# A change to a kernel

A Trainium2 kernel in Tile. Each change is traced through the code before it is run; then its result is given, and at the end why.

## The inputs

The reference program's inputs, by name, type and shape:

~~~text
x: float32 [6250, 160]
src: int32 [200000]
dst: int32 [200000]
edge_attr_10: float32 [200000, 10]
edge_attr_4: float32 [200000, 4]
edge_attr_64: float32 [200000, 64]
node_vec1: float32 [6250, 1]
node_vec1_n2: float32 [6250, 1]
node_vec1_n3: float32 [6250, 1]
L0_gnn_Ws_sc_a: float32 [64, 64]
L0_gnn_Wv_sc_a: float32 [32, 32]
L0_gnn_Ws_sc_c: float32 [64, 64]
L0_gnn_Wv_sc_c: float32 [32, 32]
L0_gnn_Ws_l1_a: float32 [64, 64]
L0_gnn_Wv_l1_a: float32 [32, 32]
L0_gnn_Ws_l1_c: float32 [64, 64]
L0_gnn_Wv_l1_c: float32 [32, 32]
L0_gnn_W_fc1: float32 [10, 100]
L0_gnn_W_fc2: float32 [100, 192]
L0_gnn_Ws_l2_a: float32 [96, 96]
L0_gnn_Wv_l2_a: float32 [96, 96]
L0_gnn_Ws_l2_c: float32 [96, 96]
L0_gnn_Wv_l2_c: float32 [96, 96]
L0_gnn_Ws_l3: float32 [96, 64]
L0_gnn_Wv_l3: float32 [96, 32]
L1_gnn_lin1_ws: float32 [64, 64]
L1_gnn_lin1_wv: float32 [32, 32]
L1_gnn_fc_w1: float32 [64, 64]
L1_gnn_fc_w2: float32 [64, 224]
L1_gnn_sc_ws: float32 [64, 96]
L1_gnn_sc_wv: float32 [32, 32]
L1_gnn_lin2_ws: float32 [96, 96]
L1_gnn_lin2_wv: float32 [128, 32]
~~~

## The kernel

This version passes the check below.

~~~python
import math
from contextlib import ExitStack
import concourse.bass as bass
import concourse.tile as tile
from concourse import mybir
from concourse.masks import make_identity
from concourse._compat import with_exitstack
F32 = mybir.dt.float32
I32 = mybir.dt.int32
AF = mybir.ActivationFunctionType
OP = mybir.AluOpType
AX = mybir.AxisListType
ET = mybir.EngineType
P = 128
N = 6250
E = 200000
S, V = 64, 32
D = S + 3 * V
NB = (N + P - 1) // P
NT = (E + P - 1) // P
W = 32
TMIN, TMAX = 3, 12
NP = NB * P + W
CH = 48
EC = 8
BG = 4
ZERO = 8
ROWS = P * NB + P
EPS = 1e-5
C_S = math.sin(math.pi / 8.0)
C_X = math.cos(math.pi / 8.0)
def plan():
    groups, t = [], 0
    while t < NT:
        n = TMAX
        while n > TMIN:
            u = (t + n) / NT
            if 8 * n * u + u * math.sqrt(P * n) / 4 <= W - 1.4:
                break
            n -= 1
        n = min(n, NT - t)
        groups.append((t, n))
        t += n
    return groups
GROUPS = plan()
NG = len(GROUPS)
def ready():
    after = []
    for b in range(NB - 1):
        u = math.sqrt(P * (b + 1) / N)
        e = E * u + 4.5 * math.sqrt(E * u * (1 - u)) + 64
        after.append(next((g for g, (t, _) in enumerate(GROUPS) if t * P >= e), NG))
    return after + [NG]
READY = ready()
def zeroed(g):
    b = ZERO + 4 + (GROUPS[g][0] + GROUPS[g][1] - 1) // 4
    return NP if b >= NB else b * P
def rows_of(b):
    return min(P, N - b * P)
def edges_of(t):
    return min(P, E - t * P)
@with_exitstack
def kernel_body(ctx: ExitStack, tc: tile.TileContext, a, out):
    nc = tc.nc
    const = ctx.enter_context(tc.tile_pool(name="const", bufs=1))
    prologue = ExitStack()
    pre = prologue.enter_context(tc.tile_pool(name="pre", bufs=1))
    work = prologue.enter_context(tc.tile_pool(name="first", bufs=2))
    psum = ctx.enter_context(tc.tile_pool(name="psum", bufs=2, space=bass.MemoryType.PSUM))
    dram = ctx.enter_context(tc.tile_pool(name="dram", bufs=1, space=bass.MemoryType.DRAM))
    pair = [psum.tile([P, 512], F32, name=f"pair{k}", bufs=1) for k in range(2)]
    tail_n, tail_e = N - (NB - 1) * P, E - (NT - 1) * P
    table = [dram.tile([N, D], F32, name=f"table{i}") for i in range(2)]
    xmid = dram.tile([N, D], F32, name="xmid")
    xown = dram.tile([N, D], F32, name="xown")
    SLOTS = (448, 640)
    acc = [dram.tile([ROWS, SLOTS[i]], F32, name=f"acc{i}") for i in range(2)]
    sm = const.tile([P, 4, NP], F32, name="sm")
    sr = const.tile([P, NP], F32, name="sr")
    def zero(b):
        c = slice(b * P, b * P + P if b < NB - 1 else NP)
        nc.vector.memset(sm[:, :, c], 0.0)
        nc.vector.memset(sr[:, c], 0.0)
    pinned = [True]
    def matmul(*args, **kw):
        r = nc.tensor.matmul(*args, **kw)
        if pinned[0]:
            tc.keep_in_program_order(r)
    def transpose(*args):
        r = nc.tensor.transpose(*args)
        if pinned[0]:
            tc.keep_in_program_order(r)
    chunks = [range(b, min(b + BG, NB - 1)) for b in range(0, NB - 1, BG)] + [range(NB - 1, NB)]
    xs = []
    for bs in chunks:
        x = work.tile([P, BG, D], F32, name="xg", bufs=len(chunks))
        if bs[0] < NB - 1:
            nc.sync.dma_start(x, a["x_main"][:, bs[0]:bs[-1] + 1, :])
        else:
            nc.sync.dma_start(x[:tail_n, 0, :], a["x_tail"])
        xs.append(x)
    first = (const.tile([P, CH, 1], I32, name="src0"), const.tile([P, CH, 4], F32, name="ea0"))
    nc.sync.dma_start(first[0], a["src_main"][:, :CH, :])
    nc.sync.dma_start(first[1], a["ea_main"][:, :CH, :])
    def spread(t, s, v, n, q):
        nc.vector.memset(t, 0.0)
        q.dma_start(t[0:S, 0:n], a[s])
        for k in range(2):
            q.dma_start(t[S + k * V:S + k * V + V, n + k * V:n + k * V + V], a[v])
    l1 = pre.tile([P, 2, P], F32, name="l1")
    l1z = pre.tile([P, 2, V], F32, name="l1z")
    spread(l1[:, 0], "Ws_l1_a", "Wv_l1_a", S, nc.scalar)
    spread(l1[:, 1], "Ws_l1_c", "Wv_l1_c", S, nc.scalar)
    ident = const.tile([P, P], F32, name="ident")
    make_identity(nc, ident)
    for j, (k, q) in enumerate((("a", nc.scalar), ("c", nc.gpsimd))):
        for r in range(0, P, V):
            q.dma_start(l1z[r:r + V, j, :], a[f"Wv_l1_{k}"])
    nv = const.tile([P, NB, 3], F32, name="nv")
    nc.gpsimd.dma_start(nv[:, :NB - 1, :], a["nv_main"])
    nc.gpsimd.dma_start(nv[:tail_n, NB - 1, :], a["nv_tail"])
    fold = const.tile([P, W], F32, name="fold")
    nc.vector.tensor_reduce(fold, ident.rearrange("p (c w) -> p w c", w=W), AX.X, OP.add)
    rest = [const.tile([P, P], F32, name=f"rest{k}") for k in range(3)]
    for t in rest:
        nc.vector.memset(t, 0.0)
    iota = const.tile([P, W], F32, name="iota")
    nc.gpsimd.iota(iota, pattern=[[1, W]], base=0, channel_multiplier=0,
                   allow_small_or_imprecise_dtypes=True)
    d = a["dst"]
    base = const.tile([1, NG], I32, name="base")
    segments, g0 = [], 0
    while g0 < NG:
        g1 = g0
        while g1 < NG and GROUPS[g1][1] == GROUPS[g0][1]:
            g1 += 1
        segments.append((g0, g1))
        g0 = g1
    for g0, g1 in segments:
        t0, n = GROUPS[g0]
        nc.gpsimd.dma_start(base[:, g0:g1], bass.AP(tensor=d.tensor, offset=d.offset + t0 * P,
                                                    ap=[[0, 1], [n * P, g1 - g0]]))
    raw = pre.tile([P, NT], I32, name="raw")
    nc.gpsimd.memset(raw[:, NT - 1:], 0)
    nc.gpsimd.dma_start(raw[:, :NT - 1], a["dst_main"][:, :, 0])
    nc.gpsimd.dma_start(raw[:tail_e, NT - 1:], a["dst_tail"])
    fc1 = [const.tile([P, 100], F32, name="fc1_0"), const.tile([P, P], F32, name="fc1_1")]
    for t in fc1:
        nc.gpsimd.memset(t, 0.0)
    nc.gpsimd.dma_start(fc1[0][0:10], a["W_fc1"])
    fc2 = [const.tile([100, 192], F32, name="fc2_0"), const.tile([P, 224], F32, name="fc2_1")]
    for c0, at, n in ((64, 0, 64), (0, 64, 64), (128, 128, 64)):
        nc.gpsimd.dma_start(fc2[0][:, at:at + n], a["W_fc2"][:, c0:c0 + n])
    w23 = pre.tile([96, 480], F32, name="w23")
    at = 0
    for k, n in (("Ws_l2_a_t", 96), ("Ws_l2_c_t", 96), ("Ws_l3", S),
                 ("Wv_l2_a_t", 96), ("Wv_l2_c_t", 96), ("Wv_l3", V)):
        nc.gpsimd.dma_start(w23[:, at:at + n], a[k])
        at += n
    rm0 = const.tile([96, 4, 2, S + V], F32, name="rm0")
    rr0 = const.tile([64, 2, 2 * V], F32, name="rr0")
    rm1 = const.tile([P, 4, 192], F32, name="rm1")
    rr1 = const.tile([P, 192], F32, name="rr1")
    for t in (rm0, rr0, rm1, rr1):
        nc.gpsimd.memset(t, 0.0)
    limits = pre.tile([1, 2, NG], F32, name="limits")
    nc.gpsimd.memset(limits[:, 0], 0.0)
    for b, g in enumerate(READY):
        if g < NG:
            nc.gpsimd.memset(limits[:, 0, g:min(READY[b + 1], NG)], float(P * (b + 1)))
    g0 = 0
    while g0 < NG:
        g1 = g0
        while g1 < NG and zeroed(g1) == zeroed(g0):
            g1 += 1
        nc.gpsimd.memset(limits[:, 1, g0:g1], float(zeroed(g0) - W))
        g0 = g1
    eps = const.tile([P, 1], F32, name="eps")
    nc.gpsimd.memset(eps, EPS)
    def turn_nodes(bs, x):
        m, n = len(bs), rows_of(bs[0])
        p = psum.tile([P, 512], F32, name="pw", bufs=3)
        for j in range(m):
            transpose(p[:, j * P:j * P + n], x[:n, j, 0:P], ident[:n, :n])
        last = work.tile([P, BG * V], F32, name="xz")
        nc.vector.tensor_copy(last[:n, :m * V].rearrange("p (j d) -> p j d", d=V), x[:n, 0:m, P:D])
        z = pair[0][:, 0:P]
        transpose(z[:m * V, :n], last[:n, :m * V], ident[:n, :n])
        xt = work.tile([P, BG * P], F32, name="xt", bufs=2)
        zt = work.tile([P, P], F32, name="zt", bufs=2)
        w = (m - 1) * P + n
        if (bs[0] // BG) % 2:
            nc.scalar.activation(xt[:, :w], p[:, :w], AF.Copy)
        else:
            nc.vector.tensor_copy(xt[:, :w], p[:, :w])
        nc.scalar.activation(zt[:m * V, :n], z[:m * V, :n], AF.Copy)
        return xt, zt
    def send_nodes(bs, xt, zt):
        n = rows_of(bs[0])
        rows = work.tile([P, BG, D], F32, name="rg", bufs=2)
        qs = []
        for j in range(len(bs)):
            tag, k = (("pg", 2), ("pn", 1), ("pg", 2), (None, 0))[j]
            p = psum.tile([P, 512], F32, name=tag, bufs=k) if tag else pair[1]
            q = p[:n, :2 * D].rearrange("p (w d) -> p w d", w=2)
            matmul(q[:, :, 0:P], xt[:, j * P:j * P + n], l1, start=True, stop=True)
            qs.append(q)
        for j, q in enumerate(qs):
            v = slice(j * V, j * V + V)
            matmul(q[:, :, P:D], zt[v, :n], l1z[v], start=True, stop=True,
                   tile_position=(j * V, 0))
        for j, (b, q) in enumerate(zip(bs, qs)):
            t = rows[:n, j, :]
            nc.scalar.activation(t, q[:, 0, :], AF.Copy, scale=nv[:n, b, 0:1])
            nc.vector.scalar_tensor_tensor(t, q[:, 1, :], nv[:n, b, 1:2], t,
                                           op0=OP.mult, op1=OP.add)
        if n == P:
            nc.sync.dma_start(
                table[0][bs[0] * P:(bs[-1] + 1) * P, :].rearrange("(j p) d -> p j d", p=P),
                rows[:, :len(bs), :])
        else:
            nc.sync.dma_start(table[0][bs[0] * P:N, :], rows[:n, 0, :])
    ones = pre.tile([1, P], F32, name="ones")
    nc.vector.memset(ones, 1.0)
    off = const.tile([P, NT], F32, name="off")
    flag = const.tile([1, 1], I32, name="flag")
    over = pre.tile([P, 1], F32, name="over")
    tops = pre.tile([1, 2], F32, name="tops")
    def check():
        basef = pre.tile([1, NG], F32, name="basef")
        nc.vector.tensor_copy(basef, base)
        nc.vector.tensor_copy(off, raw)
        p = psum.tile([P, 512], F32, name="pw", bufs=3)
        matmul(p[:, :NG], ones, basef, start=True, stop=True)
        for g0, g1 in segments:
            t0, n = GROUPS[g0]
            m = g1 - g0
            o = off[:, t0:t0 + m * n].rearrange("p (g t) -> p g t", t=n)
            nc.vector.tensor_tensor(o, o, p[:, g0:g1, None].to_broadcast([P, m, n]), OP.subtract)
        nc.vector.memset(off[tail_e:, NT - 1:], 0.0)
        ends = pre.tile([P, 2], F32, name="ends")
        nc.vector.tensor_reduce(ends[:, 0:1], off, AX.X, OP.max)
        nc.vector.tensor_reduce(ends[:, 1:2], off, AX.X, OP.min)
        nc.vector.tensor_scalar(ends[:, 0:1], ends[:, 0:1], float(W - 1), None, op0=OP.subtract)
        nc.vector.scalar_tensor_tensor(over, ends[:, 1:2], -1.0, ends[:, 0:1],
                                       op0=OP.mult, op1=OP.max)
        nc.vector.tensor_tensor(limits[:, 0], limits[:, 0], basef, OP.subtract)
        nc.vector.tensor_tensor(limits[:, 1], basef, limits[:, 1], OP.subtract)
        nc.vector.tensor_reduce(tops[:, 1:2], limits, AX.XY, OP.max)
    def checked():
        p = pair[0]
        transpose(p[:1, :P], over, ident)
        nc.vector.tensor_reduce(tops[:, 0:1], p[:1, :P], AX.X, OP.max)
        top = pre.tile([1, 1], F32, name="top")
        nc.vector.tensor_reduce(top, tops, AX.X, OP.max)
        nc.vector.tensor_scalar(flag, top, 0.0, None, op0=OP.is_le)
    previous = None
    for c, (bs, x) in enumerate(zip(chunks, xs)):
        now = bs, turn_nodes(bs, x)
        if previous:
            send_nodes(previous[0], *previous[1])
        previous = now
        if c == 5:
            check()
    send_nodes(previous[0], *previous[1])
    checked()
    r2, r3 = 1.0 / math.sqrt(2.0), 1.0 / math.sqrt(3.0)
    nc.vector.tensor_scalar(fc2[0][:, 160:], fc2[0][:, 160:], r3, None, op0=OP.mult)
    for b in range(ZERO):
        zero(b)
    wsc = [const.tile([P, 2, P], F32, name="wsc"), const.tile([V, 2, V], F32, name="wscz")]
    for j, k in enumerate("ac"):
        spread(wsc[0][:, j], f"Ws_sc_{k}", f"Wv_sc_{k}", S, nc.sync)
        nc.sync.dma_start(wsc[1][:, j], a[f"Wv_sc_{k}"])
    who = [const.tile([P, 288], F32, name="who"), const.tile([V, 2 * V], F32, name="whoz")]
    spread(who[0][:, 0:P], "lin1_ws", "lin1_wv", S, nc.sync)
    spread(who[0][:, P:], "sc_ws", "sc_wv", 96, nc.sync)
    nc.sync.dma_start(who[1][:, 0:V], a["lin1_wv"])
    nc.sync.dma_start(who[1][:, V:], a["sc_wv"])
    r32 = 1.0 / math.sqrt(32.0)
    for o, f in ((who[0][:S], 0.125), (who[0][S:], r32), (who[1], r32)):
        nc.vector.tensor_scalar(o, o, f, None, op0=OP.mult)
    own = const.tile([P, NB, 2], F32, name="own")
    gets = const.tile([P, NB, 2], F32, name="gets")
    half = const.tile([P, NB, 1], F32, name="half")
    for n, bs in ((P, slice(0, NB - 1)), (tail_n, slice(NB - 1, NB))):
        nc.vector.tensor_scalar(own[:n, bs], nv[:n, bs, 0:2], C_S, None, op0=OP.mult)
        nc.vector.tensor_scalar(half[:n, bs], nv[:n, bs, 0:1], 0.5, None, op0=OP.mult)
        m = bs.stop - bs.start
        nc.vector.scalar_tensor_tensor(
            gets[:n, bs], nv[:n, bs, 0:2], C_X / 4.0, nv[:n, bs, 2:3].to_broadcast([n, m, 2]),
            op0=OP.mult, op1=OP.mult)
    p = psum.tile([P, 512], F32, name="pw", bufs=3)
    q = p[:96, :192].rearrange("p (j d) -> p j d", j=2)
    for j in range(2):
        for o, w, m in ((q[:, j, 0:S], w23[:, j * 96:j * 96 + 96], w23[:, 192:256]),
                        (q[:, j, S:], w23[:, 256 + j * 96:352 + j * 96], w23[:, 448:480])):
            matmul(o, w, m, start=True, stop=True)
        for k in range(2):
            matmul(p[k * V:k * V + V, 192 + j * V:224 + j * V],
                   w23[:, 320 + j * 96:352 + j * 96], w23[:, 448:480], start=True, stop=True,
                   tile_position=(0, k * V))
    nc.vector.tensor_copy(rm0[0:64, 0, :, 0:S], q[0:64, :, 0:S])
    nc.vector.tensor_copy(rm0[64:96, 0, :, S:], q[64:96, :, S:])
    for c, at_c, at_d in ((1, (32, 64), 0), (2, (0, 64), 32), (3, (0, 32), 64)):
        for k, r in enumerate(at_c):
            nc.vector.tensor_copy(rm0[r:r + 32, c, :, S:], q[32 * k:32 * k + 32, :, S:])
        nc.vector.tensor_copy(rm0[at_d:at_d + 32, c, :, 0:S], q[64:96, :, 0:S])
    for k in range(2):
        nc.vector.tensor_copy(
            rr0[k * V:k * V + V, :, k * V:k * V + V],
            p[k * V:k * V + V, 192:256].rearrange("p (j d) -> p j d", j=2))
    nc.sync.dma_start(fc1[0][64:74], a["W_fc1"])
    nc.sync.dma_start(fc1[1][:64, :64], a["fc_w1"])
    nc.sync.dma_start(fc1[1][64:, 64:], a["fc_w1"])
    for r in (0, 64):
        for c0, at, n in ((64, 0, 64), (0, 64, 64), (128, 128, 96)):
            nc.sync.dma_start(fc2[1][r:r + 64, at:at + n], a["fc_w2"][:, c0:c0 + n])
    for at, n, f in ((0, 160, 0.125), (160, 32, r3 / 8), (192, 32, r2 / 8)):
        nc.vector.tensor_scalar(fc2[1][:, at:at + n], fc2[1][:, at:at + n], f, None, op0=OP.mult)
    vx, vy, vz = (slice(96 + c * V, 96 + (c + 1) * V) for c in range(3))
    ss = slice(0, 96)
    l2s, l2v = a["lin2_ws"], a["lin2_wv"]
    A0, A1, C0, C1, B, Dd, F = (l2s[0:32], l2s[32:64], l2v[0:32], l2v[32:64], l2v[64:96], l2s[64:96],
                                l2v[96:128])
    rows = (((B, vx), (A0, ss), (B, vy), (A1, ss), (B, vz)),
            ((C0, vx), (F, vz), (C1, vx), (Dd, ss), (F, vy)),
            ((F, vz), (C0, vy), (C1, vy), (F, vx), (Dd, ss)),
            ((F, vy), (Dd, ss), (C0, vz), (F, vx), (C1, vz)))
    pieces = []
    for c, parts in enumerate(rows):
        pieces += [(rm1[32 * k:32 * k + 32, c, v], w) for k, (w, v) in enumerate(parts[:4])]
        pieces.append((rr1[32 * c:32 * c + 32, parts[4][1]], parts[4][0]))
    for o, i in pieces:
        nc.sync.dma_start(o, i)
    fs, fv = 0.25 / math.sqrt(96.0), 0.25 / math.sqrt(128.0)
    for o, f in ((rm1[:, :, 0:96], fs), (rm1[:, :, 96:], fv), (rr1[:, 0:96], fs),
                 (rr1[:, 96:], fv), (rm1[32:64, 1, vz], -1.0), (rm1[96:128, 2, vx], -1.0),
                 (rm1[0:32, 3, vy], -1.0)):
        nc.vector.tensor_scalar(o, o, f, None, op0=OP.mult)
    prologue.close()
    def turned(x, work, tag, bufs):
        n = x.shape[0]
        p = psum.tile([P, 512], F32, name=tag, bufs=bufs)
        transpose(p[:, 0:n], x[:, 0:P], ident[:n, :n])
        transpose(p[:V, P:P + n], x[:, P:D], ident[:n, :n])
        xt = work.tile([P, 2, P], F32, name="xt")
        nc.scalar.activation(xt[:, 0, :n], p[:, 0:n], AF.Copy)
        nc.scalar.activation(xt[:V, 1, :n], p[:V, P:P + n], AF.Copy)
        return xt
    def mixed(xt, n, w, tag, bufs):
        p = psum.tile([P, 512], F32, name=tag, bufs=bufs)
        q = p[:n, :2 * D].rearrange("p (w d) -> p w d", w=2)
        matmul(q[:, :, 0:P], xt[:, 0, :n], w[0], start=True, stop=True)
        matmul(q[:, :, P:D], xt[:V, 1, :n], w[1], start=True, stop=True)
        return q
    def normed(y, mv):
        n = y.shape[0]
        nc.vector.bn_stats(mv[:n, 2:8], y)
        nc.vector.bn_aggr(mv[:n, 0:2], mv[:n, 2:8])
        nc.scalar.activation(mv[:n, 1:2], mv[:n, 1:2], AF.Sqrt, bias=eps[:n])
        nc.vector.reciprocal(mv[:n, 1:2], mv[:n, 1:2])
        nc.vector.tensor_scalar(y, y, mv[:n, 0:1], mv[:n, 1:2], op0=OP.subtract, op1=OP.mult)
    owned = set()
    def own_nodes(b, work):
        n = rows_of(b)
        rows = slice(b * P, b * P + n)
        (fetch, self_part, self_mix), _ = second_nodes(b, work, False, "ne")
        def store():
            nc.scalar.dma_start(xown[rows, :], self_mix()[:n])
            owned.add(b)
        return [fetch, self_part, store]
    def second_nodes(b, work, clear, name="nx"):
        n = rows_of(b)
        rows = slice(b * P, b * P + n)
        st = {}
        def fetch():
            x = st["x"] = work.tile([P, D], F32, name=name, bufs=4 if name == "nx" else 1)
            if b in owned:
                nc.sync.dma_start(x[:n], xown[rows, :])
            else:
                nc.sync.dma_start(x[:n], a["x_main"][:, b, :] if b < NB - 1 else a["x_tail"])
        def self_part():
            st["xs"] = turned(st["x"][:n], work, "pn", 1)
        def self_mix():
            x = st["x"]
            q = mixed(st["xs"], n, wsc, "pn", 1)
            for k in range(2):
                nc.vector.scalar_tensor_tensor(x[:n], q[:, k, :], own[:n, b, k:k + 1], x[:n],
                                               op0=OP.mult, op1=OP.add)
            return x
        def summed():
            p = psum.tile([P, 512], F32, name="pn", bufs=1)
            q = p[:n, :2 * D].rearrange("p (w d) -> p w d", w=2)
            for c in range(4):
                l = sm[:96, c, rows]
                if c < 2:
                    matmul(q[:, :, 0:S + V], l, rm0[:, c], start=(c == 0), stop=False)
                else:
                    v = S + (c - 1) * V
                    matmul(q[:, :, 0:S], l, rm0[:, c, :, 0:S], start=False, stop=False)
                    matmul(q[:, :, v:v + V], l, rm0[:, c, :, S:], start=False, stop=False)
            matmul(q[:, :, S + V:D], sr[:64, rows], rr0, start=False, stop=True)
            y = st["x"][:n]
            for k in range(2):
                nc.vector.scalar_tensor_tensor(y, q[:, k, :], gets[:n, b, k:k + 1], y,
                                               op0=OP.mult, op1=OP.add)
            mv = work.tile([P, 8], F32, name="mv")
            normed(y, mv)
        def turn():
            st["xt"] = turned(st["x"][:n], work, "pn", 1)
        def mix():
            xt = st["xt"]
            p = psum.tile([P, 512], F32, name="pn", bufs=1)
            matmul(p[:n, 0:P], xt[:, 0, :n], who[0][:, :P], start=True, stop=True)
            matmul(p[:n, P:D], xt[:V, 1, :n], who[1][:, :V], start=True, stop=True)
            r = work.tile([P, D], F32, name="nr")
            nc.scalar.activation(r[:n], p[:n, 0:D], AF.Copy, scale=nv[:n, b, 0:1])
            nc.scalar.dma_start(table[1][rows, :], r[:n])
            nc.scalar.dma_start(xmid[rows, :], st["x"][:n])
            if clear:
                nc.vector.memset(sm[:, :, b * P:b * P + P], 0.0)
                nc.vector.memset(sr[:, b * P:b * P + P], 0.0)
        return [fetch] + [self_part, self_mix] * (b not in owned), [summed, turn, mix]
    def last_nodes(b, work, clear):
        n = rows_of(b)
        rows = slice(b * P, b * P + n)
        st = {}
        def fetch():
            x = st["x"] = work.tile([P, D], F32, name="nx", bufs=4)
            nc.sync.dma_start(x[:n], xmid[rows, :])
        def self_part():
            st["xs"] = turned(st["x"][:n], work, "pn", 1)
        def self_mix():
            xt = st["xs"]
            p = psum.tile([P, 512], F32, name="pn", bufs=1)
            matmul(p[:n, 0:160], xt[:, 0, :n], who[0][:, P:], start=True, stop=True)
            matmul(p[:n, 160:192], xt[:V, 1, :n], who[1][:, V:], start=True, stop=True)
            o = st["o"] = work.tile([P, 192], F32, name="no", bufs=4)
            nc.scalar.activation(o[:n], p[:n, 0:192], AF.Copy)
        def summed():
            x, o = st["x"][:n], st["o"][:n]
            p = psum.tile([P, 512], F32, name="pn", bufs=1)
            q = p[:n, :192]
            matmul(q, sr[:, rows], rr1, start=True, stop=False)
            matmul(q[:, 0:160], sm[:, 0, rows], rm1[:, 0, 0:160], start=False, stop=False)
            for c in (1, 2, 3):
                v = slice(96 if c == 2 else 0, 192)
                matmul(q[:, v], sm[:, c, rows], rm1[:, c, v], start=False, stop=(c == 3))
            nc.vector.tensor_tensor(o, q, o, OP.add)
            f = nv[:n, b, 0:1]
            y = work.tile([P, D], F32, name="nr")
            nc.scalar.activation(y[:n, 0:S], o[:, 0:S], AF.Silu, scale=f)
            gate = work.tile([P, V], F32, name="gate")
            nc.scalar.activation(gate[:n], o[:, S:96], AF.Tanh, scale=half[:n, b])
            nc.vector.tensor_scalar(gate[:n], gate[:n], 1.0, half[:n, b], op0=OP.add, op1=OP.mult)
            nc.vector.tensor_tensor(
                y[:n, S:D].rearrange("p (c d) -> p c d", c=3),
                o[:, 96:192].rearrange("p (c d) -> p c d", c=3),
                gate[:n, None, :].to_broadcast([n, 3, V]), OP.mult)
            nc.vector.tensor_tensor(x, y[:n], x, OP.add)
            mv = work.tile([P, 8], F32, name="mv")
            normed(x, mv)
            nc.scalar.dma_start(out[rows, :], x)
        return [fetch, self_part, self_mix], [summed]
    def windows(i, loads, work, inputs_of):
        nw = (192, 224)[i]
        scalar = lambda w, place: (w, V, 0, 2, place, 2)
        vector = lambda w, place, step, c=0, n=3: (w, 0, S + c * V, n, place, step)
        kinds = ((scalar(0, 2), scalar(S, 5), vector(128, 9, 2), vector(160, 0, 3)),
                 (scalar(0, 2), scalar(S, 10), vector(128, 9, 2), vector(160, 5, 3, 0, 2),
                  vector(160, 1, 1, 2, 1), vector(192, 0, 3)))[i]
        sums = (((5, 2, 5), (0, 2, 3), (2, 1, 3), (2, 2, 3)),
                ((9, 1, 5), (2, 1, 5), (0, 2, 5), (0, 1, 5)))[i]
        made = {}
        def scalars(c):
            t0, t1 = c * CH, min((c + 1) * CH, NT)
            m = min(t1, NT - 1) - t0
            if c == 0:
                s, e = first
            else:
                s = loads.tile([P, CH, 1], I32, name="src")
                e = loads.tile([P, CH, 4], F32, name="ea")
                nc.sync.dma_start(s[:, :m], a["src_main"][:, t0:t0 + m, :])
                nc.sync.dma_start(e[:, :m], a["ea_main"][:, t0:t0 + m, :])
            if t1 == NT:
                nc.sync.dma_start(s[:tail_e, m, :], a["src_tail"])
                nc.sync.dma_start(e[:tail_e, m, :], a["ea_tail"])
            made["c", c] = (s, e)
        def of(t):
            if ("c", t // CH) not in made:
                scalars(t // CH)
            s, e = made["c", t // CH]
            k, n = t % CH, edges_of(t)
            return s[:n, k, :], off[:n, t:t + 1], e[:n, k, :]
        def inputs(c):
            e0 = c * EC * P
            n = min(EC * P, E - e0)
            k, of_e = ((10, a["e10"]), (64, a["e64"]))[i]
            e = inputs_of[c % 3]
            for h in range(2):
                if i == 0 and n == EC * P:
                    nc.sync.dma_start(
                        e[h * 64:h * 64 + k].rearrange("p (u m) -> p u m", m=2 * P),
                        of_e[:, e0:e0 + n].rearrange("p (u h m) -> p u h m", h=2, m=2 * P)[:, :, h])
                    continue
                for u in range(0, n, 4 * P):
                    r = u + h * 2 * P
                    m = min(2 * P, n - r)
                    if m > 0:
                        nc.sync.dma_start(e[h * 64:h * 64 + k, u // 2:u // 2 + m],
                                          of_e[:, e0 + r:e0 + r + m])
            made["e", c] = e
        def hidden(u):
            t0 = 4 * u
            c = t0 // EC
            for k in (c, c + 1):
                if ("e", k) not in made and k * EC < NT:
                    inputs(k)
            e = made["e", c]
            n = min(4 * P, E - t0 * P)
            h = work.tile([P, 512], F32, name="h", bufs=2)
            at = (t0 % EC) * P // 2
            m = min(n, 2 * P)
            if i == 0:
                halves = [(0, m)] + [(1, n - m)] * (n > m)
                for j, m in halves:
                    k = slice(64 * j, 64 * j + 64)
                    matmul(pair[j][:100, :m], fc1[0][k], e[k, at:at + m], start=True, stop=True)
                for j, m in halves:
                    nc.scalar.activation(h[:100, 2 * P * j:2 * P * j + m], pair[j][:100, :m], AF.Silu)
            else:
                p = pair[u % 2]
                k = P if n > 2 * P else 64
                if n == 4 * P or n <= 2 * P:
                    parts = ((k, 0, m),)
                else:
                    parts = ((P, 0, n - 2 * P), (64, n - 2 * P, 2 * P))
                for kk, c0, c1 in parts:
                    matmul(p[:kk, c0:c1], fc1[1][:kk, :kk], e[:kk, at + c0:at + c1],
                           start=True, stop=True)
                    nc.scalar.activation(h[:kk, c0:c1], p[:kk, c0:c1], AF.Silu, scale=0.125)
            made["h", u] = h
        def weights(ps):
            for p in ps:
                pw = psum.tile([P, 512], F32, name="pw", bufs=3)
                made["w", p] = pw.rearrange("p (j d) -> p j d", j=2)
            for p, j in [(p, j) for p in ps for j in range(2)] if i == 0 else \
                    [(p, j) for j in range(2) for p in ps]:
                t = 2 * p + j
                if t < NT:
                    h, n = made["h", p // 2], edges_of(t)
                    if i == 0:
                        l, r = h[:100, (t % 4) * P:(t % 4) * P + n], fc2[0]
                    else:
                        k = slice(64 * (p % 2), 64 * (p % 2) + 64)
                        l, r = h[k, j * P:j * P + n], fc2[1][k]
                    matmul(made["w", p][:n, j, :nw], l, r, start=True, stop=True)
        def gather(p):
            g = work.tile([P, 2, D], F32, name="g", bufs=8)
            for j in range(2):
                t = 2 * p + j
                if t < NT:
                    n = edges_of(t)
                    nc.gpsimd.indirect_dma_start(
                        out=g[:n, j, :], out_offset=None, in_=table[i][:, :],
                        in_offset=bass.IndirectOffsetOnAxis(ap=of(t)[0], axis=0))
            made["g", p] = g
        def products(p):
            m = min(2, NT - 2 * p)
            n = P if m == 2 else edges_of(2 * p)
            mid = work.tile([P, 2, 14 * V], F32, name="mid", bufs=6)
            q, g = made["w", p], made["g", p]
            def parts(x, at, step, k):
                u = x[:, :, at:at + V]
                return bass.AP(tensor=u.tensor, offset=u.offset,
                               ap=[u.ap[0], u.ap[1], [step, k], [1, V]])
            for w, w_step, c, k, place, step in kinds:
                nc.vector.tensor_tensor(
                    parts(mid[:n, :m], V * place, V * step, k), parts(g[:n, :m], c, V, k),
                    parts(q[:n, :m], w, w_step, k), OP.mult)
            made["m", p] = mid
        def places(p):
            s = work.tile([P, 2, 4, W], F32, name="sel", bufs=6)
            for j in range(2):
                t = 2 * p + j
                if t < NT:
                    n = edges_of(t)
                    _, w, e = of(t)
                    made["last"] = nc.vector.scalar_tensor_tensor(
                        s[:n, j], iota[:n, None, :].to_broadcast([n, 4, W]), w,
                        e[:, :, None].to_broadcast([n, 4, W]), op0=OP.is_equal, op1=OP.mult)
            made["s", p] = s
        group_of = {}
        for g, (t0, m) in enumerate(GROUPS):
            for t in range(t0, t0 + m):
                group_of[t] = (g, t == t0, t == t0 + m - 1)
        def aggregate(t):
            g, first, last = group_of[t]
            if first:
                made["p", g] = psum.tile([P, 512], F32, name="pg", bufs=2)
            pg = made["p", g]
            n = edges_of(t)
            s, mid = made["s", t // 2], made["m", t // 2]
            for c, (at, step, k) in enumerate(sums):
                o = mid[:n, t % 2, V * at:V * at + V]
                o = bass.AP(tensor=o.tensor, offset=o.offset, ap=[o.ap[0], [V * step, k], [1, V]])
                matmul(pg[32 * c:32 * c + 32, :k * V], s[:n, t % 2, c, :], o,
                       start=first, stop=last, tile_position=(0, 32 * c))
            if last:
                r = work.tile([P, 160], F32, name="r")
                w = (96, P)[i]
                nc.scalar.activation(r[:, :w], pg[:, :w], AF.Copy)
                if i == 0:
                    nc.scalar.activation(r[:32, 96:], pg[:32, 96:160], AF.Copy)
                else:
                    for c in range(4):
                        k = slice(32 * c, 32 * c + 32)
                        nc.scalar.activation(rest[g % 3][k, k], pg[k, P:P + V], AF.Copy)
                made["r", g] = r
        def turn(g):
            r = made["r", g]
            pt = pair[g % 2][:, 2 * P:]
            if i == 0:
                transpose(pt[:96, :P], r[:, :96], ident)
                transpose(pt[:64, P:P + W], r[:32, 96:160], ident[:32, :32])
            else:
                transpose(pt[:, :P], r[:, :P], ident)
                matmul(pt[:, P:P + W], rest[g % 3], fold, start=True, stop=True)
            with tc.issue_after(made["last"].ins):
                b = nc.vector.value_load(base[0:1, g:g + 1], min_val=0, max_val=NP - W)
            at = bass.ds(b, W)
            h, k = ((96, 64), (P, P))[i]
            nc.vector.tensor_tensor(
                sm[:h, :, at], pt[:h, :P].rearrange("p (c w) -> p c w", c=4), sm[:h, :, at], OP.add)
            made["last"] = nc.vector.tensor_tensor(sr[:k, at], pt[:k, P:P + W], sr[:k, at], OP.add)
        units = (NT + 3) // 4
        pairs_of = lambda u: [p for p in (2 * u, 2 * u + 1) if 2 * p < NT]
        waiting, turned_to = [], 0
        nodes, left = (second_nodes, last_nodes)[i], list(range(NB))
        prepared, coming, going = [], [], []
        later, early = list(range(NB // 2, NB)) if i == 0 else [], []
        def prepare():
            if early:
                early.pop(0)()
            elif not coming and left and len(prepared) < 2:
                b = left.pop(0)
                if b in later:
                    later.remove(b)
                first_, then = nodes(b, work, i == 0)
                first_.pop(0)()
                coming.extend(first_)
                coming.append((b, then))
            elif len(coming) > 1:
                coming.pop(0)()
            elif later:
                early.extend(own_nodes(later.pop(0), work))
                early.pop(0)()
            if len(coming) == 1:
                prepared.append(coming.pop())
        def proceed(ends):
            if not going and prepared and READY[prepared[0][0]] <= ends:
                going.extend(prepared.pop(0)[1])
            if going:
                going.pop(0)()
            return going or prepared
        for u in range(-4, units + 1):
            before = turned_to
            if i == 0 and ZERO + 4 + u < NB:
                zero(ZERO + 4 + u)
            if u + 4 < units:
                for p in pairs_of(u + 4):
                    gather(p)
            if 0 <= u + 2 < units:
                weights(pairs_of(u + 2))
            if 0 <= u + 3 < units:
                hidden(u + 3)
            if 0 <= u + 2 < units:
                for p in pairs_of(u + 2):
                    places(p)
                    products(p)
            if u >= 0:
                ended, waiting = waiting, []
                for t in range(4 * u, min(4 * u + 4, NT)):
                    if t == 4 * u + 2:
                        prepare()
                    aggregate(t)
                    if group_of[t][2]:
                        waiting.append(group_of[t][0])
                for g in ended:
                    turn(g)
                    turned_to = g + 1
                proceed(turned_to if u + 3 > units else before)
        for g in waiting:
            turn(g)
        while coming or left:
            prepare()
        while proceed(NG):
            pass
    def general(i, loads, work):
        slots = SLOTS[i]
        parts, hid = ((10, 100), (64, 64))[i]
        nw = (192, 224)[i]
        zeros = work.tile([P, 704], F32, name="zeros", bufs=1)
        nc.gpsimd.memset(zeros, 0.0)
        rows = acc[i].rearrange("(p r) d -> p r d", p=P)
        for r in range(ROWS // P):
            nc.sync.dma_start(rows[:, r, :], zeros[:, :slots])
        pos = work.tile([P, 1], F32, name="pos", bufs=1)
        nc.gpsimd.iota(pos, pattern=[[0, 1]], base=0, channel_multiplier=1,
                       allow_small_or_imprecise_dtypes=True)
        trash = work.tile([P, 1], F32, name="trash", bufs=1)
        nc.vector.tensor_scalar(trash, pos, float(N), None, op0=OP.add)
        before = work.tile([P, P], F32, name="before", bufs=1)
        nc.gpsimd.iota(before, pattern=[[1, P]], base=0, channel_multiplier=0,
                       allow_small_or_imprecise_dtypes=True)
        nc.vector.tensor_scalar(before, before, pos, None, op0=OP.is_lt)
        def body(t, n):
            at = bass.ds(t, 1) if n == P else None
            e = loads.tile([P, EC * P], F32, name="e", bufs=2)
            es = bass.ds(t * P, n) if n == P else slice(E - n, E)
            nc.sync.dma_start(e[:parts, :n], a[("e10", "e64")[i]][:, es])
            s = loads.tile([P, CH, 1], I32, name="src")
            ea = loads.tile([P, CH, 4], F32, name="ea")
            ds_ = loads.tile([P, CH], I32, name="raw")
            for o, nm in ((s[:n, 0, :], "src"), (ea[:n, 0, :], "ea"), (ds_[:n, 0:1], "dst")):
                if n == P:
                    v = a[nm + "_main"][:, at, :].rearrange("p o d -> p (o d)")
                else:
                    v = a[nm + "_tail"]
                nc.sync.dma_start(o, v)
            dstf = work.tile([P, 1], F32, name="dstf")
            nc.vector.tensor_copy(dstf[:n], ds_[:n, 0:1])
            g = work.tile([P, 2, D], F32, name="g", bufs=8)
            g = g[:n, 0, :]
            nc.gpsimd.indirect_dma_start(
                out=g, out_offset=None, in_=table[i][:, :],
                in_offset=bass.IndirectOffsetOnAxis(ap=s[:n, 0, :], axis=0))
            ph = psum.tile([P, 512], F32, name="pn", bufs=1)
            nc.tensor.matmul(ph[:hid, :n], fc1[i][:parts, :hid], e[:parts, :n],
                             start=True, stop=True)
            h = work.tile([P, 512], F32, name="h", bufs=3)
            nc.scalar.activation(h[:hid, :n], ph[:hid, :n], AF.Silu, scale=(1.0, 0.125)[i])
            pw = psum.tile([P, 512], F32, name="pw", bufs=3)
            nc.tensor.matmul(pw[:n, :nw], h[:hid, :n], fc2[i][:hid, :nw], start=True, stop=True)
            pr = psum.tile([P, 512], F32, name="pn", bufs=1)
            nc.tensor.matmul(pr[:n, :n], dstf[:n].to_broadcast([n, n]), ident[:n, :n],
                             start=True, stop=True)
            eq = work.tile([P, P], F32, name="eq", bufs=1)
            nc.vector.tensor_scalar(eq[:n, :n], pr[:n, :n], dstf[:n], None, op0=OP.is_equal)
            dup = work.tile([P, P], F32, name="dup", bufs=1)
            nc.vector.tensor_tensor(dup[:n, :n], eq[:n, :n], before[:n, :n], OP.mult)
            some = work.tile([P, 1], F32, name="some")
            nc.vector.tensor_reduce(some[:n], dup[:n, :n], AX.X, OP.max)
            to = work.tile([P, 1], I32, name="to")
            nc.vector.scalar_tensor_tensor(to[:n], some[:n], trash[:n], dstf[:n],
                                           op0=OP.mult, op1=OP.max)
            mid = work.tile([P, 704], F32, name="zeros2", bufs=1)
            A, C = [(64, V), (96, V)], [(0, V), (32, V)]
            B, Dd, F = (128, V), (160, V), (192, V)
            gs = [(0, V), (32, V)]
            gx = [(S + c * V, V) for c in range(3)]
            a0, a1 = ((A[k], gs[k], 0) for k in range(2))
            bx, by, bz = ((B, gx[c], 0) for c in range(3))
            c0, c1 = ([(C[k], gs[k], c) for c in range(4)] for k in range(2))
            dx, dy, dz = ((Dd, gx[c], 1 + c) for c in range(3))
            f = lambda v, c: (F, gx[v], c)
            if i == 0:
                put = [a0, a1, bx, dx, c0[1], c1[1], c0[2], dy, c1[2], c0[3], c1[3], dz, by, bz]
            else:
                put = [bx, a0, by, a1, c0[1], f(1, 1), c1[1], dx, f(0, 2), c0[2], c1[2], f(2, 2),
                       f(0, 3), dz, c0[3], f(1, 3), bz, f(2, 1), dy, c1[3]]
            c0 = 0
            for (w0, m), (g0, _), c in put:
                nc.vector.scalar_tensor_tensor(
                    mid[:n, c0:c0 + m], pw[:n, w0:w0 + m], ea[:n, 0, c:c + 1], g[:, g0:g0 + m],
                    op0=OP.mult, op1=OP.mult)
                c0 += m
            assert c0 == slots, (c0, slots)
            rows_ = work.tile([P, 704], F32, name="zeros", bufs=1)
            for h0 in range(0, slots, 352):
                w = min(352, slots - h0)
                pm = psum.tile([P, 512], F32, name="pg", bufs=2)
                nc.tensor.matmul(pm[:n, :w], eq[:n, :n], mid[:n, h0:h0 + w], start=True, stop=True)
                nc.scalar.activation(rows_[:n, h0:h0 + w], pm[:n, :w], AF.Copy)
            nc.gpsimd.indirect_dma_start(
                out=acc[i][:, :], out_offset=bass.IndirectOffsetOnAxis(ap=to[:n], axis=0),
                in_=rows_[:n, :slots], in_offset=None, compute_op=OP.add)
        with tc.For_i(0, NT - 1, 1) as t:
            body(t, P)
        body(NT - 1, tail_e)
        h = (96, P)[i]
        into = [(h * k, h, lambda c, k=k: sm[:h, k, c]) for k in range(4)]
        into.append((4 * h, slots - 4 * h, lambda c: sr[:slots - 4 * h, c]))
        for b in range(NB):
            n = rows_of(b)
            r = work.tile([P, 704], F32, name="zeros", bufs=1)
            nc.sync.dma_start(r[:n, :slots], acc[i][b * P:b * P + n, :])
            for c0, m, to in into:
                p = psum.tile([P, 512], F32, name="pg", bufs=2)
                nc.tensor.transpose(p[:m, :n], r[:n, c0:c0 + m], ident[:n, :n])
                nc.vector.tensor_copy(to(slice(b * P, b * P + n)), p[:m, :n])
    ok = nc.values_load(flag[0:1, 0:1], min_val=0, max_val=1)
    with tc.If(ok > 0) as cmp:
        with tc.tile_pool(name="loads", bufs=2) as loads, \
                tc.tile_pool(name="edges", bufs=2) as work:
            inputs_of = [loads.tile([P, EC * P // 2], F32, name=f"e{k}", bufs=1) for k in range(3)]
            for e in inputs_of:
                nc.vector.memset(e, 0.0)
            for i in range(2):
                windows(i, loads, work, inputs_of)
    with cmp.Else():
        pinned[0] = False
        owned.clear()
        for i in range(2):
            with tc.tile_pool(name=f"loads{i}", bufs=2) as loads, \
                    tc.tile_pool(name=f"edges{i}", bufs=2) as work:
                general(i, loads, work)
                for b in range(NB):
                    for steps in (second_nodes, last_nodes)[i](b, work, False):
                        for step in steps:
                            step()
def _blocks(name, v):
    import numpy as _np
    v = v.reshape(v.shape[0], -1)
    full = v.shape[0] // P
    main = v[:full * P].reshape(full, P, v.shape[1]).transpose(1, 0, 2)
    return {name + "_main": _np.ascontiguousarray(main),
            name + "_tail": _np.ascontiguousarray(v[full * P:])}
def kernel(**inputs):
    import numpy as _np
    import concourse.bacc as _bacc
    import concourse.tile as _tile
    from concourse import mybir as _mybir
    from concourse.bass_utils import run_bass_kernel_spmd as _run
    i = {k: _np.asarray(v) for k, v in inputs.items()}
    x = i["x"]
    vec = x[:, S:].reshape(N, V, 3).transpose(0, 2, 1).reshape(N, 3 * V)
    nv = _np.concatenate([i["node_vec1"], i["node_vec1_n2"], i["node_vec1_n3"]], axis=1)
    arrays = {
        **_blocks("x", _np.concatenate([x[:, :S], vec], axis=1)), **_blocks("nv", nv),
        **_blocks("src", i["src"]), **_blocks("dst", i["dst"]), **_blocks("ea", i["edge_attr_4"]),
        "dst": i["dst"], "e10": i["edge_attr_10"].T, "e64": i["edge_attr_64"].T,
    }
    for k, v in i.items():
        if k.startswith(("L0_gnn_", "L1_gnn_")):
            name = k[len("L0_gnn_"):]
            arrays.update({name + "_t": v.T} if "_l2_" in name else {name: v})
    arrays = {f"in_{k}": _np.ascontiguousarray(v) for k, v in arrays.items()}
    nc = _bacc.Bacc("TRN2", target_bir_lowering=False, num_devices=1)
    args = {k[3:]: nc.dram_tensor(k, v.shape, _mybir.dt.from_np(v.dtype), kind="ExternalInput").ap()
            for k, v in arrays.items()}
    out = nc.dram_tensor("out_0", (N, D), F32, kind="ExternalOutput").ap()
    with _tile.TileContext(nc) as tc:
        kernel_body(tc, args, out)
    r = _run(nc, [arrays], core_ids=[0])
    got = r.results[0]["out_0"]
    vec = got[:, S:].reshape(N, 3, V).transpose(0, 2, 1).reshape(N, 3 * V)
    return _np.ascontiguousarray(_np.concatenate([got[:, :S], vec], axis=1))
~~~

## The check

Each version is built for the chip and then run in the instruction-level simulator with its race detector on. The run must end, and the outputs must be finite and agree with the reference within bounds. A version can fail by a data race, a semaphore race, a deadlock, NaN or inf, wrong values, a read of memory that it has not written, or a refusal by the build. The simulator fills memory that was never written with NaN and refuses most reads of bytes that still belong to an earlier tile. Tile gives a tile its slot at its first write; tiles of one tag take their slots in the order in which the code first writes them, while other ready work may be reordered; a deadlock over slots is found when the kernel is built. The race detector takes semaphore waits and drains, with what follows from them, as order. Queue order serves between TensorE's matmuls and transposes, except in the row-tile case below; on another engine it does not order a compute instruction's write after an earlier compute instruction's read, whatever the distance. It also counts as data races, when nothing orders them, two engines on one PSUM bank and 32-partition quadrant, reads included; two matmuls from different row tiles of one tiling mode into one bank and quadrant; and two Pool instructions in which different Q7 cores both read or both write the same 16 partitions, the cores being counted from each operand's start partition. A wait on an engine's compute instruction covers its earlier compute instructions. Most reads of SBUF or PSUM bytes last written under another tensor's name are refused, padding included.

## Change 1, to the kernel above

~~~diff
--- before.py
+++ after.py
@@ -90,7 +90,7 @@
         r = nc.tensor.transpose(*args)
         if pinned[0]:
             tc.keep_in_program_order(r)
-    chunks = [range(b, min(b + BG, NB - 1)) for b in range(0, NB - 1, BG)] + [range(NB - 1, NB)]
+    chunks = [range(NB - 1, NB)] + [range(b, min(b + BG, NB - 1)) for b in range(0, NB - 1, BG)]
     xs = []
     for bs in chunks:
         x = work.tile([P, BG, D], F32, name="xg", bufs=len(chunks))
@@ -104,18 +104,21 @@
     nc.sync.dma_start(first[1], a["ea_main"][:, :CH, :])
     def spread(t, s, v, n, q):
         nc.vector.memset(t, 0.0)
+        fill(t, s, v, n, q)
+    def fill(t, s, v, n, q):
         q.dma_start(t[0:S, 0:n], a[s])
         for k in range(2):
             q.dma_start(t[S + k * V:S + k * V + V, n + k * V:n + k * V + V], a[v])
     l1 = pre.tile([P, 2, P], F32, name="l1")
     l1z = pre.tile([P, 2, V], F32, name="l1z")
-    spread(l1[:, 0], "Ws_l1_a", "Wv_l1_a", S, nc.scalar)
-    spread(l1[:, 1], "Ws_l1_c", "Wv_l1_c", S, nc.scalar)
+    nc.vector.memset(l1, 0.0)
     ident = const.tile([P, P], F32, name="ident")
     make_identity(nc, ident)
     for j, (k, q) in enumerate((("a", nc.scalar), ("c", nc.gpsimd))):
-        for r in range(0, P, V):
-            q.dma_start(l1z[r:r + V, j, :], a[f"Wv_l1_{k}"])
+        fill(l1[:, j], f"Ws_l1_{k}", f"Wv_l1_{k}", S, q)
+        w = a[f"Wv_l1_{k}"]
+        q.dma_start(l1z[:, j, :], bass.AP(tensor=w.tensor, offset=w.offset,
+                                          ap=[[0, P // V], [V, V], [1, V]]))
     nv = const.tile([P, NB, 3], F32, name="nv")
     nc.gpsimd.dma_start(nv[:, :NB - 1, :], a["nv_main"])
     nc.gpsimd.dma_start(nv[:tail_n, NB - 1, :], a["nv_tail"])
@@ -189,7 +192,7 @@
         xt = work.tile([P, BG * P], F32, name="xt", bufs=2)
         zt = work.tile([P, P], F32, name="zt", bufs=2)
         w = (m - 1) * P + n
-        if (bs[0] // BG) % 2:
+        if (bs[0] // BG) % 2 and m > 1:
             nc.scalar.activation(xt[:, :w], p[:, :w], AF.Copy)
         else:
             nc.vector.tensor_copy(xt[:, :w], p[:, :w])
@@ -226,44 +229,81 @@
     flag = const.tile([1, 1], I32, name="flag")
     over = pre.tile([P, 1], F32, name="over")
     tops = pre.tile([1, 2], F32, name="tops")
-    def check():
-        basef = pre.tile([1, NG], F32, name="basef")
-        nc.vector.tensor_copy(basef, base)
-        nc.vector.tensor_copy(off, raw)
+    base_of = pre.tile([P, NG], F32, name="base_of")
+    basef = pre.tile([1, NG], F32, name="basef")
+    def bases():
+        nc.gpsimd.tensor_copy(basef, base)
+        nc.gpsimd.tensor_copy(off, raw)
         p = psum.tile([P, 512], F32, name="pw", bufs=3)
         matmul(p[:, :NG], ones, basef, start=True, stop=True)
+        nc.scalar.activation(base_of, p[:, :NG], AF.Copy)
+    def check():
         for g0, g1 in segments:
             t0, n = GROUPS[g0]
             m = g1 - g0
             o = off[:, t0:t0 + m * n].rearrange("p (g t) -> p g t", t=n)
-            nc.vector.tensor_tensor(o, o, p[:, g0:g1, None].to_broadcast([P, m, n]), OP.subtract)
-        nc.vector.memset(off[tail_e:, NT - 1:], 0.0)
-        ends = pre.tile([P, 2], F32, name="ends")
-        nc.vector.tensor_reduce(ends[:, 0:1], off, AX.X, OP.max)
-        nc.vector.tensor_reduce(ends[:, 1:2], off, AX.X, OP.min)
+            nc.gpsimd.tensor_tensor(o, o, base_of[:, g0:g1, None].to_broadcast([P, m, n]),
+                                    OP.subtract)
+        nc.gpsimd.memset(off[tail_e:, NT - 1:], 0.0)
+        nc.gpsimd.tensor_tensor(limits[:, 0], limits[:, 0], basef, OP.subtract)
+        nc.gpsimd.tensor_tensor(limits[:, 1], basef, limits[:, 1], OP.subtract)
+    ends = pre.tile([P, 2], F32, name="ends")
+    reduces = [lambda: nc.vector.tensor_reduce(ends[:, 0:1], off, AX.X, OP.max),
+               lambda: nc.vector.tensor_reduce(ends[:, 1:2], off, AX.X, OP.min),
+               lambda: nc.vector.tensor_reduce(tops[:, 1:2], limits, AX.XY, OP.max)]
+    def checked():
         nc.vector.tensor_scalar(ends[:, 0:1], ends[:, 0:1], float(W - 1), None, op0=OP.subtract)
         nc.vector.scalar_tensor_tensor(over, ends[:, 1:2], -1.0, ends[:, 0:1],
                                        op0=OP.mult, op1=OP.max)
-        nc.vector.tensor_tensor(limits[:, 0], limits[:, 0], basef, OP.subtract)
-        nc.vector.tensor_tensor(limits[:, 1], basef, limits[:, 1], OP.subtract)
-        nc.vector.tensor_reduce(tops[:, 1:2], limits, AX.XY, OP.max)
-    def checked():
         p = pair[0]
         transpose(p[:1, :P], over, ident)
         nc.vector.tensor_reduce(tops[:, 0:1], p[:1, :P], AX.X, OP.max)
         top = pre.tile([1, 1], F32, name="top")
         nc.vector.tensor_reduce(top, tops, AX.X, OP.max)
         nc.vector.tensor_scalar(flag, top, 0.0, None, op0=OP.is_le)
+    def composed():
+        p = psum.tile([P, 512], F32, name="pw", bufs=3)
+        for j in range(2):
+            for c0, w, m in ((j * 96, w23[:, j * 96:j * 96 + 96], w23[:, 192:256]),
+                             (j * 96 + S, w23[:, 256 + j * 96:352 + j * 96], w23[:, 448:480])):
+                matmul(p[:96, c0:c0 + m.shape[1]], w, m, start=True, stop=True)
+            for k in range(2):
+                matmul(p[k * V:k * V + V, 192 + j * V:224 + j * V],
+                       w23[:, 320 + j * 96:352 + j * 96], w23[:, 448:480], start=True, stop=True,
+                       tile_position=(0, k * V))
+        c = pre.tile([96, 256], F32, name="composed")
+        nc.scalar.activation(c[:, :192], p[:96, :192], AF.Copy)
+        nc.scalar.activation(c[:64, 192:], p[:64, 192:256], AF.Copy)
+        q = c[:, :192].rearrange("p (j d) -> p j d", j=2)
+        places = [(rm0[0:64, 0, :, 0:S], q[0:64, :, 0:S]), (rm0[64:96, 0, :, S:], q[64:96, :, S:])]
+        for c_, at_c, at_d in ((1, (32, 64), 0), (2, (0, 64), 32), (3, (0, 32), 64)):
+            for k, r in enumerate(at_c):
+                places.append((rm0[r:r + 32, c_, :, S:], q[32 * k:32 * k + 32, :, S:]))
+            places.append((rm0[at_d:at_d + 32, c_, :, 0:S], q[64:96, :, 0:S]))
+        for k in range(2):
+            places.append((rr0[k * V:k * V + V, :, k * V:k * V + V],
+                           c[k * V:k * V + V, 192:256].rearrange("p (j d) -> p j d", j=2)))
+        return [lambda o=o, i=i: nc.vector.tensor_copy(o, i) for o, i in places]
     previous = None
     for c, (bs, x) in enumerate(zip(chunks, xs)):
         now = bs, turn_nodes(bs, x)
         if previous:
             send_nodes(previous[0], *previous[1])
         previous = now
-        if c == 5:
+        if c == 4:
+            bases()
             check()
+        if c == 6:
+            small = composed()
+        if c > 6:
+            for step in small[:3]:
+                step()
+            small = small[3:]
+        if c >= 8 and reduces:
+            reduces.pop(0)()
+    assert not small and not reduces
+    checked()
     send_nodes(previous[0], *previous[1])
-    checked()
     r2, r3 = 1.0 / math.sqrt(2.0), 1.0 / math.sqrt(3.0)
     nc.vector.tensor_scalar(fc2[0][:, 160:], fc2[0][:, 160:], r3, None, op0=OP.mult)
     for b in range(ZERO):
@@ -290,26 +330,6 @@
         nc.vector.scalar_tensor_tensor(
             gets[:n, bs], nv[:n, bs, 0:2], C_X / 4.0, nv[:n, bs, 2:3].to_broadcast([n, m, 2]),
             op0=OP.mult, op1=OP.mult)
-    p = psum.tile([P, 512], F32, name="pw", bufs=3)
-    q = p[:96, :192].rearrange("p (j d) -> p j d", j=2)
-    for j in range(2):
-        for o, w, m in ((q[:, j, 0:S], w23[:, j * 96:j * 96 + 96], w23[:, 192:256]),
-                        (q[:, j, S:], w23[:, 256 + j * 96:352 + j * 96], w23[:, 448:480])):
-            matmul(o, w, m, start=True, stop=True)
-        for k in range(2):
-            matmul(p[k * V:k * V + V, 192 + j * V:224 + j * V],
-                   w23[:, 320 + j * 96:352 + j * 96], w23[:, 448:480], start=True, stop=True,
-                   tile_position=(0, k * V))
-    nc.vector.tensor_copy(rm0[0:64, 0, :, 0:S], q[0:64, :, 0:S])
-    nc.vector.tensor_copy(rm0[64:96, 0, :, S:], q[64:96, :, S:])
-    for c, at_c, at_d in ((1, (32, 64), 0), (2, (0, 64), 32), (3, (0, 32), 64)):
-        for k, r in enumerate(at_c):
-            nc.vector.tensor_copy(rm0[r:r + 32, c, :, S:], q[32 * k:32 * k + 32, :, S:])
-        nc.vector.tensor_copy(rm0[at_d:at_d + 32, c, :, 0:S], q[64:96, :, 0:S])
-    for k in range(2):
-        nc.vector.tensor_copy(
-            rr0[k * V:k * V + V, :, k * V:k * V + V],
-            p[k * V:k * V + V, 192:256].rearrange("p (j d) -> p j d", j=2))
     nc.sync.dma_start(fc1[0][64:74], a["W_fc1"])
     nc.sync.dma_start(fc1[1][:64, :64], a["fc_w1"])
     nc.sync.dma_start(fc1[1][64:, 64:], a["fc_w1"])
~~~

### Trace

1. The diff, hunk by hunk.
- `chunks`: the tail chunk `range(48, 49)` moves to the front; touches tags `xg`, `xt`, `zt`, `rg`, `pw`, `pg`, `pn`, `pair`.
- `spread` is split into a memset and `fill`; `l1` gets one memset, fills on the scalar and gpsimd queues; `l1z` is loaded by one broadcast DMA per j.
- `turn_nodes`: engine choice of the `xt` copy gains `and m > 1`.
- `check` splits into `bases`, `check`, `reduces`, `checked`; arithmetic on `basef`, `off`, `limits` moves from VectorE to GpSimd; new tile `base_of` [128, NG].
- `composed`: the `w23` matmuls move into the node loop (tag `pw`), through a new SBUF tile [96, 256], into `rm0`, `rr0`.
- The loop schedules these at c = 4, 6, 7 and up; `checked()` moves before the last `send_nodes`.
- The old block of matmuls and copies is removed.

2. Constants. NB = 49, tail_n = 6250 − 6144 = 106. NT = 1563, tail_e = 200000 − 199936 = 64. `chunks` has 1 + 12 = 13 entries, c = 0..12.

3. Chunk order. At c = 0, m = 1, n = 106, w = 106: `p[:, 0:106]` and `z[:32, :106]` are written and exactly these are copied. `48 // 4 = 12` is even, so VectorE copied already; `m > 1` changes nothing. At c = 1, `send_nodes` for the tail has one j, tag `pg`, reads `zt[0:32, :106]`, stores `table[0][6144:6250]`. Does a slot cycle arise? `xt` with 2 slots: turn c+2 is traced after send c, which frees it. `xg` has 13 slots for 13 chunks.

4. `l1` and `l1z`. The memset covers all of `l1`; `fill` writes `t[0:64, 0:64]`, `t[64:96, 64:96]`, `t[96:128, 96:128]`, as `spread` did, and Tile tracks the write after the memset. The source pattern `[[0, 4], [32, 32], [1, 32]]` names 4096 elements, four copies of the 32×32 weight; the destination `l1z[:, j, :]` is 128 × 32, partition 32r + i receiving row i. The Trainium skill, DMA: Bandwidth & Descriptors, allows a repeating source and forbids only a repeating destination; it warns that a leading zero-stride dim of 4 limits the engine count, a matter of speed. The row step 32 assumes a contiguous array, which `ascontiguousarray` gives. No cast is involved.

5. Counts behind `assert not small and not reduces`. `places` holds 2 + 3·(2 + 1) + 2 = 13 copies. c = 7, 8, 9, 10 take 3 each, c = 11 takes the last. `reduces` pops at c = 8, 9, 10. Both lists are empty at c = 12. The `c` inside `composed` is local and the lambdas bind `o` and `i` by default argument.

6. `composed`. Matmuls write `p[:96, 0:64]`, `[64:96]`, `[96:160]`, `[160:192]`, the same columns as `q[:, j, ...]` before, and `p[0:64, 192:256]`. All are single `start=True, stop=True` writes, so clearing of written-bits costs nothing. Only ScalarE reads the bank. Is an unwritten part of `c` read? `c[64:96, 192:]` is never written; the `rr0` copies read `c[k*V:k*V+V, 192:256]` for k = 0, 1, partitions 0..63 only. The copies have one SBUF input each. The gpsimd memsets of `rm0`, `rr0` are traced earlier and are tracked writes. The removed block held only these operations, and `w23` is still read before `prologue.close()`.

7. Tag `pw`, 3 slots. Sequence: turn 4, `bases`, turn 5, turn 6, `composed`, turn 7. Each tile is evacuated directly after its matmuls; `base_of` now frees the `bases` tile sooner than the old subtract loop did. No holder waits on a later allocation.

8. `bases`. GpSimd touches no PSUM: `basef`, `off`, `base_of` are SBUF, and ScalarE does the evacuation. The int32 to float32 copies carry values below 6250, exact. `basef` is one partition, core 0 on both operands. `off` and `raw` both start at partition 0 with 128 partitions: core k reads and writes 16k..16k+15. `raw[:, NT-1:]` was zeroed by a memset with the same mapping.

9. `check` on GpSimd, neighbour by neighbour. The subtract loop covers tiles 0..1562, so the last segment includes column 1562, on all 128 partitions, operands starting at partition 0. Core 4 writes partitions 64..79, core 7 writes 112..127. The next Pool instruction is `nc.gpsimd.memset(off[tail_e:, NT - 1:], 0.0)`, partitions 64..127 of column 1562, start partition 64. Counted from the operand's start, core 0 writes 64..79, core 1 80..95, core 2 96..111, core 3 112..127. So cores 4 and 0 write the same 16 partitions, and the same bytes, in consecutive Pool instructions; `tensor_copy(off, raw)` also wrote them with core 4.

10. Is that pair ordered? The Trainium skill, GPSIMD Engine Reference, states that consecutive Pool instructions are no barrier between cores and that a wait on the producer's completion semaphore is needed before a Pool instruction reads partitions that a different core wrote. The memset and the last subtract overlap in bytes as write after write and write after read, a dependency Tile records. If Tile turns it into a semaphore wait on Pool, that wait covers Pool's earlier compute instructions and the pair is ordered. If Tile leaves a same-engine write after write to queue order, nothing separates the cores. The printed code holds no explicit wait there, and the lines that assign waits are not printed. The memset reads nothing, so no read-after-write edge forces a wait. On VectorE the old pair had no core split; on GpSimd it matches the detector's rule on different cores writing the same 16 partitions. The suspicion stays open.

11. The result if ordered. `off[64:, 1562]` first holds 0 − base, then 0, so the minimum is not spoiled. `limits` subtracts run on partition 0, core 0 throughout, after the gpsimd memsets of `limits`. The VectorE reduces read `off` and `limits` across engines through tracked dependencies, traced at c = 8..10, after `check` at c = 4. `ends` and `tops[:, 1:2]` are written before `checked` reads them.

12. `checked()` before the last send. It writes `pair[0][:1, :128]`, the region `z` of turn 12, which ScalarE copied into `zt`; same tile, same bank, so Tile serializes transpose, ScalarE read and the VectorE reduce. The last `send_nodes` uses `pg`, `pn`, `pair[1]`, with `zt` already in SBUF, and `pair[0]` plays no part in it.

13. Space. `base_of` adds 4·NG bytes per partition and `composed` 1024 bytes to `pre`; the growth is small and released with the prologue.

14. Weighing. Counts, shapes, values, slots and operand legality close. The one open place is the memset of `off[64:, 1562]` on GpSimd, which shifts the core mapping against the preceding subtract on the same bytes. No printed line orders the two; a pass depends on a same-engine wait from Tile. The other Pool writes in the kernel start at partition 0, so this is the first pair with differing cores. The forecast is a data race at that memset, with a pass as the close alternative should the dependency become a semaphore wait.

Verdict before the run: it fails with a data race (chance of passing: 45 in 100).

### Result

The version passed the check.

## Why change 1 passed

A near version read memory that it had not written, or went out of bounds:

~~~text
RuntimeError: Attempt to read data for psum tensor pw_465 (id: 27) accessed memory that's potentially conflicting with
  - pw_382 (line 237, id: 18)
~~~

From that version to this one:

~~~diff
--- before.py
+++ after.py
@@ -273,5 +273,6 @@
                        tile_position=(0, k * V))
         c = pre.tile([96, 256], F32, name="composed")
-        nc.scalar.activation(c, p[:96, :256], AF.Copy)
+        nc.scalar.activation(c[:, :192], p[:96, :192], AF.Copy)
+        nc.scalar.activation(c[:64, 192:], p[:64, 192:256], AF.Copy)
         q = c[:, :192].rearrange("p (j d) -> p j d", j=2)
         places = [(rm0[0:64, 0, :, 0:S], q[0:64, :, 0:S]), (rm0[64:96, 0, :, S:], q[64:96, :, S:])]
~~~

The easiest place to break is the PSUM evacuation in `composed`. The matmuls fill `p[:96, 0:192]`, but columns 192:256 only through `p[k * V:k * V + V, 192 + j * V:224 + j * V]` with k = 0, 1, partitions 0..63. The corner `p[64:96, 192:256]` is not written under this tile. The split copies `p[:96, :192]` and `p[:64, 192:256]` read exactly the written region.

The near version's `nc.scalar.activation(c, p[:96, :256], AF.Copy)` read that corner. The deciding rule is the check's: most reads of bytes still belonging to an earlier tile are refused. The message names `pw_465` against `pw_382`, likely the `bases` tile, three `pw` allocations earlier. The old code was safe because its VectorE copies took only written blocks from PSUM. Nothing later reads `c[64:96, 192:]`, so the wide copy would likely spoil no output on a chip (not run).

The second risk, `nc.gpsimd.memset(off[tail_e:, NT - 1:], 0.0)`, overwrites bytes that the in-place subtract reads and writes. Tile records that dependency and likely emits a semaphore wait, which covers Pool's earlier compute instructions. The Trainium skill, GPSIMD Engine Reference, asks for such a wait where a Pool instruction reads partitions that a different core wrote. The chip case is not run.

The trace in hindsight. Step 10 went wrong in the weight it gave to a true sentence: "The memset reads nothing, so no read-after-write edge forces a wait." It assumed that Tile may leave other same-engine dependencies to queue order. The check states that outside TensorE queue order does not order a write after an earlier read. The passing kernel holds this very pair on VectorE: the in-place `tensor_tensor(o, o, ...)` reads column 1562, then `nc.vector.memset(off[tail_e:, NT - 1:], 0.0)` overwrites it, with no hand-written wait. Its pass indicates that Tile puts a wait on such a pair. Step 14 then ranked "No printed line orders the two" above a pass, although step 10 had called the dependency recorded. The race did not appear in the run.

Step 6 asked whether an unwritten part of `c` is read, but never compared the two ScalarE reads of `p` with the matmul outputs, which is where the near version failed. The counts in steps 2, 3 and 5 hold on recount.

To carry over. When piecewise PSUM reads are replaced by a bulk evacuation, compare the copied rectangle, partitions by columns, with what this tile's matmuls wrote. When a same-engine pair on overlapping bytes moves to GpSimd under Tile, check whether Tile records a dependency between the two before forecasting a race.
